# A change to a kernel

A Trainium2 kernel in Tile. Each change is traced through the code before it is run; then its result is given, and at the end why.

## The kernel

This version passes the check below. Parts that the changes do not touch are left out, as marked.

~~~python
from contextlib import ExitStack
import math
import concourse.bass as bass
import concourse.tile as tile
from concourse import mybir
from concourse.masks import make_identity
from concourse._compat import with_exitstack
F32 = mybir.dt.float32
F32R = mybir.dt.float32r
I32 = mybir.dt.int32
BF16 = mybir.dt.bfloat16
AF = mybir.ActivationFunctionType
ALU = mybir.AluOpType
P = 128
class EdgePlan:
    def __init__(self, n_nodes, n_tiles, n_free, nb):
        per_node = 1.0 + n_free / n_nodes
        def edge_of(node, sign):
            q = min(node, n_nodes) / n_nodes
            return node * per_node + sign * (4.0 * math.sqrt(n_free * q * (1.0 - q)) + 1.0)
        self.window = []
        for j in range(n_tiles):
# ... lines 23 to 30 left out
        self.blocks = [[b for b in range(nb) if lo < (b + 1) * P and hi > b * P] for lo, hi in self.window]
class Plan:
    class Op:
        pass
    def __init__(self, buffers):
        self.buffers, self.ops = dict(buffers), []
    def op(self, engine, us, fn, after=(), take=(), give=(), lag=0.08, rank=None, order=False):
        o = Plan.Op()
        o.engine, o.us, o.fn, o.take, o.give, o.lag, o.rank = engine, us, fn, list(take), list(give), lag, rank
        if engine == "PE":
            o.lag = max(lag, 0.25)
        o.after = [(a, a.us if order and a.engine == engine else a.us + (0.0 if a.engine == engine == "PE" else a.lag))
                   for a in after if a is not None]
        o.n, o.at, o.nexts = len(self.ops), None, []
        for a, _ in o.after:
            a.nexts.append(o)
        self.ops.append(o)
        return o
    def emit(self):
        for o in reversed(self.ops):
            o.tail = o.us + o.lag + max((b.tail for b in o.nexts), default=0.0)
        order = self.times()
        for o in order:
            if o.fn:
                o.fn()
    def times(self):
        left, order, t = list(self.ops), [], 0.0
# ... lines 58 to 88 left out
def gnn_layer(ctx, tc, x, edges, w_self, w_rel, w_ffn1, w_ffn2, rows_in, bf1_in, out, n_edges):
    nc = tc.nc
    N, D = out.shape
    R = w_rel.shape[0]
    F = w_ffn1.shape[1]
    NT = edges.shape[2]
    NB = -(-N // P)
    NP = NB * P
    KD = D // P
    KF = F // P
    EPS = 1e-5
    ep = EdgePlan(N, NT, n_edges - N, NB)
    plan = ep.blocks
    NC = R * NB
    HOTS = 4
    OUTER = (0, NB - 1)
    tiles_of = {b: [j for j in range(NT) if plan[j] == [b]] for b in OUTER}
    outer = [(b, tiles_of[b][0], len(tiles_of[b])) for b in OUTER]
    def window(b, j):
        return max(ep.window[j][0], b * P), min(ep.window[j][1], (b + 1) * P)
    PE, DVE, ACT = mybir.EngineType.PE, mybir.EngineType.DVE, mybir.EngineType.Activation
    const = ctx.enter_context(tc.tile_pool(name="const", bufs=1))
    work = ctx.enter_context(tc.tile_pool(name="work", bufs=2))
    dram = ctx.enter_context(tc.tile_pool(name="dram", bufs=1, space=bass.MemoryType.DRAM))
    ps = ctx.enter_context(tc.tile_pool(name="ps", bufs=4, space=bass.MemoryType.PSUM))
    ps_acc = ctx.enter_context(tc.tile_pool(name="ps_acc", bufs=3, space=bass.MemoryType.PSUM))
    ps_one = ctx.enter_context(tc.tile_pool(name="ps_one", bufs=1, space=bass.MemoryType.PSUM))
    early_stack = ctx.enter_context(ExitStack())
    early = early_stack.enter_context(tc.tile_pool(name="early", bufs=1))
    xs = const.tile([P, NB, D], F32, name="xs")
    brel_bc = early.tile([P, R * D], F32, name="brel_bc")
    rows = const.tile([P, 6 * D], F32, name="rows")
    ed = const.tile([P, 4, NT], I32, name="ed")
    ws_sb = const.tile([P, KD, D], F32, name="ws_sb")
    bf1 = const.tile([P, KF], F32, name="bf1")
    w1_sb = const.tile([P, KD, F], F32, name="w1_sb")
    w2_sb = const.tile([P, KF, D], F32, name="w2_sb")
    def load_x(b0, b1):
        nc.sync.dma_start(xs[:, b0:b1, :], x[b0 * P:b1 * P, :].rearrange("(b p) d -> p b d", p=P))
    def load_wr(r, ks=((0, KD),)):
        wr_sb.setdefault(r, None)
        if wr_sb[r] is None:
            wr_sb[r] = early.tile([P, KD, D], F32, tag="wr", name=f"wr_{r}", bufs=2)
        for k0, k1 in ks:
            nc.sync.dma_start(wr_sb[r][:, k0:k1, :],
                              w_rel[r, k0 * P:k1 * P, :].rearrange("(k p) n -> p k n", p=P))
    wr_sb = {}
    def load_rows(to, n0, n1):
        nc.sync.dma_start(to, bass.AP(tensor=rows_in.tensor, offset=rows_in.offset + n0,
                                      ap=[[0, P], [1, n1 - n0]]))
    load_x(0, 1)
# ... lines 140 to 144 left out
    load_rows(brel_bc[:, :D], 0, D)
    load_x(3, NB)
    nc.sync.dma_start(ed, edges)
    load_rows(brel_bc[:, D:], D, R * D)
    load_wr(1)
    load_rows(rows, R * D, (R + 6) * D)
    def later_loads(r):
        if r == 0:
            load_wr(2)
            nc.sync.dma_start(ws_sb, w_self.rearrange("(k p) n -> p k n", p=P))
            nc.sync.dma_start(bf1, bf1_in)
        if r == 1:
            load_wr(3)
            nc.sync.dma_start(w1_sb, w_ffn1.rearrange("(k p) f -> p k f", p=P))
        if r == 2:
            nc.sync.dma_start(w2_sb, w_ffn2.rearrange("(k p) n -> p k n", p=P))
    bself_bc, g1_bc, b1_bc, g2_bc, b2_bc, bf2_bc = (
        rows[:, i * D:(i + 1) * D] for i in range(6))
    zeros = const.tile([P, D], BF16, name="zeros")
    nc.vector.memset(zeros, 0.0)
    ident = const.tile([P, P], F32, name="ident")
    make_identity(nc, ident)
    ones = const.tile([P, 1], F32, name="ones")
    nc.vector.memset(ones, 1.0)
    gelu_of = const.tile([P, 1], F32, name="gelu_of")
    half = const.tile([P, 1], F32, name="half")
    nc.vector.memset(half, -0.5)
    rs_col = const.tile([P, 1], F32, name="rs_col")
    nc.vector.memset(rs_col, -8192.0)
    node_row = const.tile([P, NP], F32, name="node_row")
    nc.gpsimd.iota(node_row, pattern=[[1, NP]], base=0, channel_multiplier=0,
                   allow_small_or_imprecise_dtypes=True)
    def variance(in_, name):
        st = work.tile([P, 6], F32, tag="bn", name=f"st_{name}", bufs=HOTS)
        nc.vector.bn_stats(st, in_)
        return aggregate(st, name)
    def aggregate(st, name):
        mv = work.tile([P, 2], F32, tag="mv", name=f"mv_{name}", bufs=HOTS)
        nc.vector.bn_aggr(mv, st)
        t = work.tile([P, 3], F32, tag="rs", name=f"rs_{name}", bufs=HOTS)
        nc.vector.tensor_scalar(t[:, 0:1], mv[:, 1:2], EPS, None, op0=ALU.add)
        return mv[:, 0:1], t
    RS = -8192.0
    def rsqrt_pow(t, scale):
        v, y = t[:, 0:1], t[:, 1:2]
        nc.gpsimd.tensor_tensor(y, v, half, op=ALU.pow)
        if scale:
            nc.gpsimd.tensor_tensor(y, y, rs_col, op=ALU.mult)
        return y
    def turn(in_, name, n=KD):
        p = ps.tile([P, KD, P], F32, tag="ps", name=f"tp_{name}")
        for k in range(n):
            nc.tensor.transpose(p[:, k, :], in_[:, k * P:(k + 1) * P], ident)
        return p
    def transposed(dest, in_, i, name):
        n = dest.shape[1]
        nc.scalar.copy(dest[:, :, i * P:(i + 1) * P], turn(in_, name, n)[:, :n, :])
    z = const.tile([P, NB, D], F32, name="z")
    hT = const.tile([P, KD, NP], F32, tag="T", name="hT")
    def pre_norm(i, mean, t):
        rstd = rsqrt_pow(t, False)
        nb_ = work.tile([P, 1], F32, tag="nb", name=f"nb_{i}", bufs=4)
        nc.vector.tensor_scalar(nb_, mean, rstd, -1.0, op0=ALU.mult, op1=ALU.mult)
        for c in (slice(0, D // 2), slice(D // 2, D)) if i == 0 else (slice(0, D),):
            nc.scalar.activation(z[:, i, c], xs[:, i, c], AF.Relu, bias=nb_, scale=rstd)
    table = dram.tile([R * NP, D], F32, name="table")
    KEPT = 5
    kept = {}
    def table_rows(r, i, between=None):
        p = ps.tile([P, D], F32, tag="ps", name=f"pt_{r}_{i}")
        for k in range(KD):
            if k == KD // 2 and between:
                between()
            nc.tensor.matmul(p, hT[:, k, i * P:(i + 1) * P], wr_sb[r][:, k, :],
                             start=(k == 0), stop=(k == KD - 1))
        c = r * NB + i
        if c >= NC - KEPT:
            m = kept[c] = const.tile([P, D], F32, name=f"m_{c}")
        else:
            m = early.tile([P, D], F32, tag="msg", name=f"m_{c}", bufs=3)
        nc.vector.tensor_add(m, p, brel_bc[:, r * D:(r + 1) * D])
        row0 = r * NP + i * P
        nc.sync.dma_start(table[row0:row0 + P, :], m)
    def self_part(i):
        p = []
        def half_of(k0):
            if k0 == 0:
                p.append(ps.tile([P, D], F32, tag="ps", name=f"pz_{i}"))
            for k in range(k0, k0 + KD // 2):
                nc.tensor.matmul(p[0], hT[:, k, i * P:(i + 1) * P], ws_sb[:, k, :],
                                 start=(k == 0), stop=(k == KD - 1))
        def added():
            nc.vector.tensor_add(z[:, i, :], p[0], z[:, i, :])
        def keep():
            nc.sync.dma_start(z_kept[i * P:(i + 1) * P, :], z[:, i, :])
        return (lambda: half_of(0)), (lambda: half_of(KD // 2)), added, keep
    z_kept = dram.tile([NP, D], F32, name="z_kept")
    fl = const.tile([P, 3, NT], F32, name="fl")
    src_f, dst_f, typ_f = fl[:, 0, :], fl[:, 1, :], fl[:, 2, :]
    wgt = ed[:, 3, :].bitcast(F32)
    row_i = const.tile([P, NT], I32, name="row_i")
    n_out = const.tile([1, 1], I32, name="n_out")
    lim = early.tile([P, 4, NT], F32, name="lim")
# ... lines 248 to 251 left out
    def set_limits(a):
        j0 = 0
        for j in range(1, NT + 1):
            if j == NT or limits[j][a] != limits[j0][a]:
                nc.gpsimd.memset(lim[:, a, j0:j], float(limits[j0][a]))
                j0 = j
    def edge_columns():
        nc.vector.scalar_tensor_tensor(row_i, typ_f, float(NP), src_f, op0=ALU.mult, op1=ALU.add)
    def count_outside():
        nc.vector.tensor_tensor(lim[:, 0, :], dst_f, lim[:, 0, :], op=ALU.is_lt)
        nc.vector.tensor_tensor(lim[:, 1, :], dst_f, lim[:, 1, :], op=ALU.is_ge)
        nc.vector.tensor_scalar(lim[:, 3, :], lim[:, 2, :], float(ep.width), None, op0=ALU.is_ge)
        nc.vector.tensor_scalar(lim[:, 2, :], lim[:, 2, :], 0.0, None, op0=ALU.is_lt)
        cnt = const.tile([P, 1], F32, name="cnt")
        nc.vector.reduce_sum(cnt, lim.rearrange("p a t -> p (a t)"), axis=mybir.AxisListType.X)
        def total():
            pcnt = ps.tile([P, D], F32, tag="ps", name="pcnt")
            nc.tensor.matmul(pcnt[0:1, 0:1], cnt, ones, start=True, stop=True)
            nc.vector.tensor_copy(n_out, pcnt[0:1, 0:1])
        return total
    NE = sum(n for _, _, n in outer)
    GW = D // NC
    outer_tiles = [(b, j) for b, j0, n in outer for j in range(j0, j0 + n)]
    bank_of = []
    for b, j in outer_tiles:
        lo, hi = window(b, j)
        if not bank_of or bank_of[-1][0] != b or hi - bank_of[-1][1] > GW:
            bank_of.append([b, lo, hi])
        else:
            bank_of.append(bank_of[-1])
            bank_of[-1][2] = hi
    key = early.tile([P, 3, NE], F32, name="key")
    sums_w = {}
    key_row = early.tile([P, GW * NC], F32, name="key_row")
    nc.gpsimd.iota(key_row, pattern=[[1, GW * NC]], base=0, channel_multiplier=0,
                   allow_small_or_imprecise_dtypes=True)
    w2 = early.tile([P, 2, NE], F32R, name="w2")
    def outer_columns():
# ... lines 290 to 292 left out
        for b, j0, n in outer:
            to, at = slice(k, k + n), slice(j0, j0 + n)
            nc.vector.tensor_scalar(ki[:, 0, to], ed[:, 0, at], P - 1, None, op0=ALU.bitwise_and)
            nc.vector.tensor_scalar(ki[:, 1, to], ed[:, 0, at], 7, None, op0=ALU.logical_shift_right)
            nc.vector.tensor_scalar(key[:, 2, to], lim[:, 0, at], float(b * P), None, op0=ALU.max)
            nc.vector.tensor_sub(key[:, 2, to], dst_f[:, at], key[:, 2, to])
            nc.vector.tensor_copy(w2[:, 0, to], wgt[:, at])
# ... lines 300 to 311 left out
    def empty_bank(k):
        b, n0, n1 = bank_of[k]
        p, t = bank[-1], early.tile([P, D], F32, tag="sum", name=f"sum_{b}_{n0}", bufs=3)
        if b not in sums_w:
            sums_w[b] = const.tile([P, NC, P], F32, name=f"sums_w{b}")
# ... lines 317 to 333 left out
    def first_of_bank(k):
        return k == 0 or bank_of[k - 1] is not bank_of[k]
    def outer_hots(k0, n):
        oh = early.tile([P, 2, P], F32, tag="os", name=f"os_{k0}", bufs=2)
        ohw = early.tile([P, 2, 2, P], F32R, tag="ohw", name=f"ohw_{k0}", bufs=OH)
# ... lines 339 to 341 left out
        for k in range(k0, k0 + n):
# ... lines 343 to 349 left out
            ow = early.tile([P, GW * NC], F32R, tag="od", name=f"od_{k}", bufs=OD)
# ... lines 351 to 354 left out
    def outer_sums(k0, n, ohw, ows):
        for k, ow in zip(range(k0, k0 + n), ows):
# ... lines 357 to 359 left out
            if first_of_bank(k):
                bank.append(ps_acc.tile([P, D], F32, tag="acc", name=f"bank_{k}"))
# ... lines 362 to 368 left out
    rdeg = const.tile([P, NB], F32, name="rdeg")
    W = ep.width
    starts = early.tile([P, -(-NT // 8), 8], F32, name="starts")
    nc.gpsimd.iota(starts, pattern=[[ep.s8, -(-NT // 8)], [ep.s1, 8]], base=ep.base, channel_multiplier=0,
                   allow_small_or_imprecise_dtypes=True)
    dst_mod = const.tile([P, NT], F32, name="dst_mod")
    mod_i = early.tile([P, NT], I32, name="mod_i")
    def degree_columns():
        nc.vector.tensor_sub(lim[:, 2, :], dst_f, starts.rearrange("p a b -> p (a b)")[:, :NT])
        rel = early.tile([P, NT], BF16, name="rel")
        nc.vector.tensor_copy(rel, lim[:, 2, :])
        row_w = const.tile([P, W], BF16, name="row_w")
        nc.vector.tensor_copy(row_w, node_row[:, :W])
        w3 = const.tile([P, NT, 3], BF16, name="w3")
        rest = early.tile([P, NT], F32, name="rest")
# ... lines 384 to 390 left out
    def degree_hots(j0, nj, rel, row_w, w3):
        oc = work.tile([P, nj, W], BF16, tag="oc", name=f"oc_{j0}", bufs=HOTS)
        nc.vector.tensor_tensor(oc, rel[:, j0:j0 + nj].unsqueeze(2).to_broadcast([P, nj, W]),
                                row_w.unsqueeze(1).to_broadcast([P, nj, W]), op=ALU.is_equal)
        return j0, nj, oc, w3
    pdeg = {}
    def degree_sums(j0, nj, oc, w3):
        for j in range(j0, j0 + nj):
            s = ep.starts[j]
            lo, hi = max(s, 0), min(s + W, NP)
            for q in range(lo // D, (hi - 1) // D + 1):
                a, z_ = max(lo, q * D), min(hi, (q + 1) * D)
                if q not in pdeg:
                    pool, tag = (ps_one, "one") if q == 0 else (ps, "ps")
                    pdeg[q] = pool.tile([P, D], F32, tag=tag, name=f"pdeg_{q}")
                    nc.tensor.matmul(pdeg[q][:3, :], zeros[:, :3], zeros, start=True, stop=False)
                last = j == NT - 1 or ep.starts[j + 1] >= (q + 1) * D
                nc.tensor.matmul(pdeg[q][:3, a - q * D:z_ - q * D], w3[:, j, :], oc[:, j - j0, a - s:z_ - s],
                                 start=False, stop=last)
    dg = const.tile([3, NP], F32, name="dg")
    def degree_end():
        for q, p in pdeg.items():
            n = min(D, NP - q * D)
            nc.vector.tensor_copy(dg[:, q * D:q * D + n], p[:3, :n])
        def spread_rows():
            pr = ps.tile([P, D], F32, tag="ps", name="pr")
            for b in range(NB):
                nc.tensor.matmul(pr[:, b:b + 1], dg[:, b * P:(b + 1) * P], ones[:3, :], start=True, stop=True)
            nc.vector.tensor_scalar(rdeg, pr[:, :NB], 1.0, None, op0=ALU.max)
            nc.vector.reciprocal(rdeg, rdeg)
        return spread_rows
    def rsqrt_steps(box, first):
        def col(j):
            return box["t"][:, j:j + 1]
        def guess():
            v, y = col(0), col(1)
            nc.vector.tensor_scalar(y.bitcast(I32), v.bitcast(I32), 1, None, op0=ALU.logical_shift_right)
            nc.vector.tensor_scalar(y.bitcast(I32), y.bitcast(I32), -1.0, float(0x5F3759DF),
                                    op0=ALU.mult, op1=ALU.add)
        def improve(three):
            v, y, a = col(0), col(1), col(2)
            nc.vector.scalar_tensor_tensor(a, y, v, y, op0=ALU.mult, op1=ALU.mult)
            nc.vector.scalar_tensor_tensor(y, a, three, y, op0=ALU.subtract, op1=ALU.mult)
        return [("r0", "DVE", 0.36, guess, [first])] + [
            (f"r{i + 1}", "DVE", 0.40, lambda three=three: improve(three), [f"r{i}"])
            for i, three in enumerate((3.0, 12.0, 768.0))]
    def first_norm(zi, name, got, pool_pow=False):
        def stats_():
            got["st"] = work.tile([P, 6], F32, tag="bn", name=f"st_z{name}", bufs=HOTS)
            nc.vector.bn_stats(got["st"], zi)
        def mean_():
            got["mean"], got["t"] = aggregate(got["st"], f"z{name}")
        def centred():
            got["a"] = edge.tile([P, D], F32, tag="ow", name=f"za_{name}", bufs=OW)
            nc.vector.scalar_tensor_tensor(got["a"], zi, got["mean"], g1_bc, op0=ALU.subtract, op1=ALU.mult)
        def scaled():
            got["x1"] = edge.tile([P, D], F32, tag="ow", name=f"x1_{name}", bufs=OW)
            nc.vector.scalar_tensor_tensor(got["x1"], got["a"], got["t"][:, 1:2], b1_bc, op0=ALU.mult, op1=ALU.add)
        def bias():
            nc.vector.tensor_add(zi, got["x1"], bf2_bc)
        rs = [("r3", "POOL", 1.2, lambda: rsqrt_pow(got["t"], True), ["mean"])] if pool_pow else \
            rsqrt_steps(got, "mean")
        return [("st", "DVE", 0.68, stats_, []), ("mean", "DVE", 0.36, mean_, ["st"])] + rs + [
            ("a", "DVE", 0.70, centred, ["mean"]), ("x1", "DVE", 0.72, scaled, ["a", "r3"]),
            ("bias", "DVE", 0.66, bias, ["x1"])]
    def feed_forward(x1T_b, box, members, name, halves=False):
        H = 5 * D // 8
        nn = members[-1][0].stop
        pus = {}
        def up(f):
            pu = pus[f] = ps.tile([P, D], F32, tag="ps", name=f"pu_{name}_{f}")
            for k in range(KD):
                nc.tensor.matmul(pu[:, :nn], w1_sb[:, k, f * P:(f + 1) * P], x1T_b[:, k, :nn],
                                 start=(k == 0), stop=(k == KD - 1))
        def act(f):
            nc.scalar.activation(box["gT"][:, f, :nn], pus[f][:, :nn], AF.Gelu, bias=bf1[:, f:f + 1])
        def down(i):
            at, zi, xi, store = members[i]
            n = at.stop - at.start
            cols = [slice(0, H), slice(H, D)] if halves else [slice(0, D)]
            po, got = {}, {}
            def part(h, f0, f1):
                c = cols[h]
                w = c.stop - c.start
                if f0 == 0:
                    po[h] = ps.tile([P, D], F32, tag="ps", name=f"po_{name}_{i}_{h}")
                for f in range(f0, f1):
                    nc.tensor.matmul(po[h][:n, :w], box["gT"][:, f, at], w2_sb[:, f, c],
                                     start=(f == 0), stop=(f == KF - 1))
            def summed(h):
                c = cols[h]
                if h == 0:
                    got["y"] = edge.tile([P, D], F32, tag="ow", name=f"y_{name}_{i}", bufs=OW)
                    got["st"] = work.tile([P, 2, 6], F32, tag="bn", name=f"st_y{name}_{i}", bufs=HOTS)
                    if n < P:
                        nc.vector.tensor_copy(got["y"], zi)
                nc.vector.tensor_add(got["y"][:n, c], po[h][:n, :c.stop - c.start], zi[:n, c])
            def stats_(h):
                nc.vector.bn_stats(got["st"][:, h, :], got["y"][:, cols[h]])
            def mean_():
                got["mean"], got["t"] = aggregate(got["st"][:, :len(cols), :], f"y{name}_{i}")
            def centred():
                got["a"] = edge.tile([P, D], F32, tag="ow", name=f"ya_{name}_{i}", bufs=OW)
                nc.vector.scalar_tensor_tensor(got["a"], got["y"], got["mean"], g2_bc,
                                               op0=ALU.subtract, op1=ALU.mult)
            def scaled():
                for c in cols:
                    nc.vector.scalar_tensor_tensor(got["y"][:, c], got["a"][:, c], got["t"][:, 1:2], xi[:, c],
                                                   op0=ALU.mult, op1=ALU.add)
                    store(got["y"], c)
            n_f = 2 * len(cols)
            parts = [(h, f, f + n_f, n_f * 0.87 * (cols[h].stop - cols[h].start) / D, lambda h=h, f=f: part(h, f, f + n_f))
                     for h in range(len(cols)) for f in range(0, KF, n_f)]
            norm = []
            for h in range(len(cols)):
                w = (cols[h].stop - cols[h].start) / D
                norm.append((f"y{h}", "DVE", 0.66 * w + (0.5 if n < P else 0.0), lambda h=h: summed(h),
                             [f"po{h}", "z"] + ([f"y{h - 1}"] if h else [])))
                norm.append((f"st{h}", "DVE", 0.70 * w, lambda h=h: stats_(h), [f"y{h}"]))
            norm.append(("mean", "DVE", 0.36, mean_, [f"st{h}" for h in range(len(cols))]))
            norm += rsqrt_steps(got, "mean")
            norm.append(("a", "DVE", 0.70, centred, ["mean"]))
            norm.append(("scaled", "DVE", 0.72, scaled, ["a", "r3"]))
            norm.append(("stored", "SP", 0.0, None, ["scaled"]))
            return parts, norm
        return [(lambda f=f: up(f), lambda f=f: act(f)) for f in range(KF)], [down(i) for i in range(len(members))]
    def store_block(b, o, c):
        n = min(P, N - b * P)
        whole = n if n == P else n // 16 * 16
        nc.sync.dma_start(out[b * P:b * P + whole, c], o[:whole, c])
        if whole < n:
            nc.scalar.dma_start(out[b * P + whole:N, c], o[whole:n, c])
    DG = 27
    MS = 7
    OD = 7
    OH = 4
    WARM = 13
    HL = 6
    LO = 5
    OHS = 5
    OW = 6
    GT = 2
    GATHER = 1.35
    KEEP = 6.0
    LA = 5
    chunks = [(j0, min(DG, NT - j0)) for j0 in range(0, NT, DG)]
    groups, k = [], 0
    for _, _, n in outer:
        groups += [(k + a, min(2, n - a)) for a in range(0, n, 2)]
        k += n
    with tc.manual_schedule(engines={PE, DVE, ACT, mybir.EngineType.Pool}):
        stats = variance(xs[:, 0, :], "x0")
        def next_norm(i):
            nonlocal stats
            if i < NB:
                pre_norm(i, *stats)
            if i + 1 < NB:
                stats = variance(xs[:, i + 1, :], f"x{i + 1}")
        warm = ps_one.tile([P, D], F32, tag="one", name="warm")
        for _ in range(WARM):
            nc.tensor.matmul(warm, zeros[:, :P], zeros, start=True, stop=True)
        next_norm(0)
        hots, hots_1, made = [], [], 0
        for k in (0, 2):
            transposed(hT[:, k:k + 2], z[:, 0, k * P:(k + 2) * P], 0, f"h0_{k}")
        next_norm(1)
        set_limits(0)
        for r in range(R):
            for i in range(NB):
                def next_transposed():
                    transposed(hT, z[:, i + 1, :], i + 1, f"h{i + 1}")
                    next_norm(i + 2)
                table_rows(r, i, next_transposed if r == 0 and i + 1 < NB else None)
                while hots_1:
                    outer_sums(*hots_1.pop(0))
                if (r, i) == (0, 2):
                    outer_columns()
                for _ in range(2):
                    if (r, i) >= (0, 2) and groups:
                        hots_1.append(outer_hots(*groups.pop(0)))
                if (r, i) == (0, NB - 1):
                    set_limits(1)
                if (r, i) == (1, 0):
# ... lines 574 to 583 left out
                if hots and (r, i) > (2, 2):
                    degree_sums(*hots.pop(0))
                if r >= 2 and i > 0 and made < len(chunks):
                    hots.append(degree_hots(*chunks[made], *cols))
                    made += 1
                if (r, i) == (2, NB - 1):
                    total_outside = count_outside()
            later_loads(r)
# ... lines 592 to 595 left out
        spread_rows = degree_end()
    early_stack.close()
    edge = ctx.enter_context(tc.tile_pool(name="edge", bufs=3))
    x1T = const.tile([P, KD, NP], F32, tag="T", name="x1T")
    of_sum = {}
    for j in range(NT):
        if len(plan[j]) > 1 or plan[j][0] not in OUTER:
            of_sum.setdefault(tuple(plan[j]), []).append(j)
    order_of = sorted(of_sum, key=lambda bs: (not set(bs) & set(OUTER), -bs[0] if set(bs) & set(OUTER) else bs))
    inner = [b for b in range(NB) if b not in OUTER]
    together = [[OUTER[1]], [OUTER[0]]] + [[b] for b in inner]
    place = {b: i for i, b in enumerate(b for bs in together for b in bs)}
    G = 4
    todo = Plan(dict(ms=MS, hi=HL, lo=LO, oh=OHS, tr=LA, ps=4, acc=3, one=1, ow=2 * OW, gT=2 * GT))
    op = todo.op
    at_ = {}
    turned_down = op("PE", 0.3, lambda: at_.update(spread=spread_rows()), rank=(2, 0.5), take=["ps"])
    spread = op("DVE", 0.5, None, after=[turned_down], give=["ps"], rank=(0.6,))
    def read_outside():
        at_["outside"] = nc.values_load(n_out[0:1, 0:1], min_val=0, max_val=2 * P * NT)
    own = {}
    for n, b in enumerate((OUTER[1], inner[-1], OUTER[0], inner[0], inner[1])):
        first, second, added, kept_ = self_part(b)
        rank = (2, (0, 1, 3, 5, 6)[n])
        s = op("PE", 1.735, first, take=["ps"], rank=rank)
        s = op("PE", 1.735, second, after=[s], lag=0.25, rank=rank)
        s = op("DVE", 0.68, added, after=[s], give=["ps"], rank=(0.6,))
        own[b] = op("SP", 0.1, kept_, after=[s], lag=KEEP, rank=(0, 0))
    acc = {}
    adds = {b: [] for b in range(NB)}
    def gather(j, ms):
        ms[j] = edge.tile([P, D], F32, tag="ms", name=f"ms_{j}", bufs=MS)
        nc.gpsimd.indirect_dma_start(
            out=ms[j], out_offset=None, in_=table[:, :],
            in_offset=bass.IndirectOffsetOnAxis(ap=row_i[:, j:j + 1], axis=0))
    def high(j, ms, hi):
        hi[j] = edge.tile([P, D], F32R, tag="hi", name=f"hi_{j}", bufs=HL)
        nc.scalar.activation(hi[j], ms[j], AF.Copy, scale=wgt[:, j:j + 1])
    def low(j, ms, hi, lo):
        lo[j] = edge.tile([P, D], F32R, tag="lo", name=f"lo_{j}", bufs=LO)
        nc.vector.scalar_tensor_tensor(lo[j], ms[j], wgt[:, j:j + 1], hi[j].bitcast(F32),
                                       op0=ALU.mult, op1=ALU.subtract)
    def edge_hots(bs, j, ng, ohs):
        ohs[0] = edge.tile([P, G, P], F32R, tag="oh", name=f"oh_{j}", bufs=OHS)
        d, row = (dst_f, node_row[:, bs[0] * P:(bs[0] + 1) * P]) if len(bs) == 1 else (dst_mod, node_row[:, :P])
        nc.vector.tensor_tensor(
            ohs[0][:, :ng, :], d[:, j:j + ng].unsqueeze(2).to_broadcast([P, ng, P]),
            row.unsqueeze(1).to_broadcast([P, ng, P]), op=ALU.is_equal)
    def edge_sum(bs, j, k, ohs, hi, lo):
        tiles = of_sum[bs]
        if j == tiles[0]:
            acc[bs] = ps_acc.tile([P, D], F32, tag="acc", name=f"acc{bs[0]}_{len(bs)}")
        nc.tensor.matmul(acc[bs], ohs[0][:, k, :], hi[j], start=(j == tiles[0]), stop=False)
        nc.tensor.matmul(acc[bs], ohs[0][:, k, :], lo[j], start=False, stop=(j == tiles[-1]))
    def add_to(b, of, rows_):
        nc.vector.scalar_tensor_tensor(z[rows_, b, :], of()[rows_, :], rdeg[rows_, b:b + 1], z[rows_, b, :],
                                       op0=ALU.mult, op1=ALU.add)
    H = P // 2
    ms, hi, lo = {}, {}, {}
    g_last, n = None, 0
    for bs in order_of:
        tiles = of_sum[bs]
        m = None
        for k, j in enumerate(tiles):
            rank = (0, n)
            if k % G == 0:
                ng, ohs = min(G, len(tiles) - k), [None]
                hots_op = op("DVE", 0.17 * ng + 0.03, lambda bs=bs, j=j, ng=ng, ohs=ohs: edge_hots(bs, j, ng, ohs),
                             take=["oh"], rank=(0.5, n))
            g_last = op("POOL", GATHER, lambda j=j: gather(j, ms), after=[g_last], take=["ms"], lag=2.6, order=True,
                        rank=rank)
            h = op("ACT", 0.69, lambda j=j: high(j, ms, hi), after=[g_last], take=["hi"], rank=rank)
            l = op("DVE", 0.70, lambda j=j: low(j, ms, hi, lo), after=[h], take=["lo"], give=["ms"], rank=rank)
            end = j == tiles[-1]
            m = op("PE", 0.47, lambda bs=bs, j=j, k=k, ohs=ohs: edge_sum(bs, j, k % G, ohs, hi, lo),
                   after=[h, l, hots_op, m], take=["acc"] if k == 0 else [],
                   give=["hi", "lo"] + (["oh"] if end or k % G == G - 1 else []), lag=0.25, rank=rank)
            n += 1
        for q, b in enumerate(bs):
            half_ = slice(0, P) if len(bs) == 1 else slice(H, P) if q == 0 else slice(0, H)
            m = op("DVE", 0.72, lambda b=b, bs=bs, half_=half_: add_to(b, lambda: acc[bs], half_),
                   after=[m, spread, own[b]], give=["acc"] if b == bs[-1] else [], rank=(1, n))
            adds[b].append(m)
    def chunk_load(c, q):
        kept[c] = edge.tile([P, D], F32, tag="tr", name=f"tr_{c}_{q}", bufs=LA)
        nc.sync.dma_start(kept[c], table[c * P:(c + 1) * P, :])
    def chunk_sum(b, c, i):
        if i == 0:
            acc[b,] = ps_one.tile([P, D], F32, tag="one", name=f"acc{b}")
        nc.tensor.matmul(acc[b,], sums_w[b][:, c, :], kept[c], start=(i == 0), stop=(i == NC - 1))
    first_pass = list(range(NC - KEPT, NC)) + list(range(NC - KEPT))
    second_pass = first_pass[:-LA - 1:-1] + first_pass[:-LA]
    m = ld = None
    c_ready = {}
    for q, b in enumerate((OUTER[1], OUTER[0])):
        chunks_ = second_pass if q else first_pass
        for i, c in enumerate(chunks_):
            stays = c >= NC - KEPT
            again = i < LA if q else i >= NC - LA
            if not stays and not (q and again):
                ld = op("SP", 0.3, lambda c=c, q=q: chunk_load(c, q), after=[ld], take=["tr"], lag=4.5, order=True,
                        rank=(0, i))
                c_ready[c] = ld
            m = op("PE", 0.87, lambda b=b, c=c, i=i: chunk_sum(b, c, i), after=[m, c_ready.get(c)],
                   take=["one"] if i == 0 else [], give=[] if stays or (again and not q) else ["tr"], lag=0.25,
                   rank=(2, 2 + 2 * q + 0.01 * i))
            if (q, i) == (0, 8):
                t = op("PE", 0.1, lambda: total_outside(), after=[m], take=["ps"], give=["ps"], lag=2.0, rank=(2, 2.085))
            if (q, i) == (0, 16):
                op("PE", 0.1, read_outside, after=[t, m], rank=(2, 2.165))
        adds[b].append(op("DVE", 0.72, lambda b=b: add_to(b, lambda: acc[b,], slice(0, P)),
                          after=[m, spread, own[b]], give=["one"], rank=(1, n)))
    turned = {}
    sums_done = {}
    for b in range(NB):
        got, dep = {}, adds[b]
        steps = first_norm(z[:, b, :], b, got, pool_pow=(b == inner[-1]))
        made = {}
        for name, eng, us, fn, needs in steps:
            made[name] = op(eng, us, fn, after=[made[a] for a in needs] if needs else dep,
                            take=["ow"] * (2 if name in ("a", "x1") else 0),
                            give=["ow"] * {"x1": 2, "bias": 1}.get(name, 0), rank=None)
        p = [None]
        t = op("PE", 0.46, lambda got=got, p=p, b=b: p.__setitem__(0, turn(got["x1"], f"x1_{b}")),
               after=[made["x1"]], take=["ps"], give=["ow"], rank=(3,))
        turned[b] = op("ACT", 0.62, lambda p=p, b=b: nc.scalar.copy(x1T[:, :, place[b] * P:(place[b] + 1) * P], p[0]),
                       after=[t], give=["ps"], rank=None)
        sums_done[b] = made["bias"]
    d_last = None
    for blocks in together:
        members, n = [], 0
        last = blocks == together[-1]
        for b in blocks:
            nb_ = min(P, N - b * P)
            members.append((slice(n, n + nb_), z[:, b, :], xs[:, b, :], lambda o, c, b=b: store_block(b, o, c)))
            n += nb_
        at = place[blocks[0]] * P
        box = {}
        def new_gT(box=box, name=blocks[0]):
            box["gT"] = edge.tile([P, KF, P], F32, tag="gT", name=f"gT_{name}", bufs=GT)
        ups, downs = feed_forward(x1T[:, :, at:at + len(blocks) * P], box, members, blocks[0], halves=last)
        gel = []
        for f, (up, act) in enumerate(ups):
            d_last = op("PE", 1.66 if len(blocks) > 1 else 0.89,
                        (lambda up=up, new_gT=new_gT: (new_gT(), up())) if f == 0 else up,
                        after=[turned[b] for b in blocks] + [d_last], take=["ps"] + (["gT"] * 2 if f == 0 else []),
                        rank=None)
            gel.append(op("ACT", 0.46 if len(blocks) > 1 else 0.37, act, after=[d_last], give=["ps"], rank=None))
        for i, (parts, norm) in enumerate(downs):
            made, d = {}, None
            for h, f0, f1, us, fn in parts:
                d = op("PE", us, fn, after=gel[f0:f1] + [d], take=["ps"] if f0 == 0 else [],
                       give=["gT"] * (2 // len(downs)) if f1 == KF and h == parts[-1][0] else [], rank=None)
                made[f"po{h}"] = d
            made["z"] = sums_done[blocks[i]]
            for name, eng, us, fn, needs in norm:
                made[name] = op(eng, us, fn, after=[made[a] for a in needs],
                                take=["ow"] * (2 if name in ("y0", "a") else 0),
                                give=["ps"] if name[0] == "y" else ["ow"] * 4 if name == "stored" else [], rank=None)
    with tc.manual_schedule(engines={PE, DVE, ACT, mybir.EngineType.Pool, mybir.EngineType.SP}):
        todo.emit()
    with tc.If(at_["outside"] > 0):
        NG = N // NB
        dg = const.tile([P, NB], F32, name="dg_all")
        nc.vector.memset(dg, 0.0)
        nc.vector.memset(z, 0.0)
        with tc.For_i(0, NT, 1) as j:
            gi = const.tile([P, 1], I32, name="gi")
            nc.vector.tensor_copy(gi, row_i[:, bass.ds(j, 1)])
            gw = const.tile([P, 2], F32, name="gw")
            nc.vector.tensor_copy(gw[:, 0:1], dst_f[:, bass.ds(j, 1)])
            nc.vector.tensor_copy(gw[:, 1:2], wgt[:, bass.ds(j, 1)])
            gm = edge.tile([P, D], F32, tag="ow", name="gm", bufs=OW)
            nc.gpsimd.indirect_dma_start(
                out=gm, out_offset=None, in_=table[:, :],
                in_offset=bass.IndirectOffsetOnAxis(ap=gi[:, 0:1], axis=0))
            go = const.tile([P, NP], F32, tag="T", name="go")
            nc.vector.tensor_scalar(go, node_row, gw[:, 0:1], gw[:, 1:2],
                                    op0=ALU.is_equal, op1=ALU.mult)
            pd = ps.tile([P, D], F32, tag="ps", name="pd")
            for b in range(NB):
                pg = ps_one.tile([P, D], F32, tag="one", name=f"pg{b}")
                nc.tensor.matmul(pg[:NG], go[:, b * NG:(b + 1) * NG], gm, start=True, stop=True)
                nc.vector.tensor_add(z[:NG, b, :], z[:NG, b, :], pg[:NG])
                nc.tensor.matmul(pd[:NG, b:b + 1], go[:, b * NG:(b + 1) * NG], ones, start=True, stop=True)
            nc.vector.tensor_add(dg[:NG], dg[:NG], pd[:NG, :NB])
        nc.vector.tensor_scalar(dg, dg, 1.0, None, op0=ALU.max)
        nc.vector.reciprocal(dg, dg)
        with tc.For_i(0, NB, 1) as b:
            zb = edge.tile([P, D], F32, tag="ms", name="zb", bufs=MS)
            nc.sync.dma_start(zb, z_kept[bass.ds(b * NG, P), :])
            xb = edge.tile([P, D], F32, tag="ms", name="xb", bufs=MS)
            nc.sync.dma_start(xb, x[bass.ds(b * NG, P), :])
            nc.vector.tensor_add(xb, xb, b2_bc)
            rd = work.tile([P, 1], F32, tag="rd", name="rd")
            nc.vector.tensor_copy(rd, dg[:, bass.ds(b, 1)])
            ext = edge.tile([P, D], F32, tag="ms", name="ext", bufs=MS)
            nc.vector.tensor_copy(ext, z[:, bass.ds(b, 1), :].rearrange("p b d -> p (b d)"))
            nc.vector.scalar_tensor_tensor(zb, ext, rd, zb, op0=ALU.mult, op1=ALU.add)
            got = {}
            for _, _, _, step, _ in first_norm(zb, "again", got):
                step()
            x1T = const.tile([P, KD, NP], F32, tag="T", name="x1T_again")
            transposed(x1T, got["x1"], 0, "x1_again")
            box = {"gT": edge.tile([P, KF, P], F32, tag="gT", name="gT_again", bufs=GT)}
            ups, downs = feed_forward(
                x1T[:, :, :P], box,
                [(slice(0, P), zb, xb, lambda o, c: nc.sync.dma_start(out[bass.ds(b * NG, NG), :], o[:NG]))], "again")
            for up, act in ups:
                up()
                act()
            for parts, norm in downs:
                for *_, step in parts:
                    step()
# ... lines 810 to 812 left out
_WS = ["L0_gnn_W_self", "L0_gnn_W_rel", "L0_gnn_W_ffn1", "L0_gnn_W_ffn2"]
_ROWS = ["L0_gnn_b_rel", "L0_gnn_b_self", "L0_gnn_ln1_g", "L0_gnn_ln1_b", "L0_gnn_ln2_g",
         "L0_gnn_ln2_b", "L0_gnn_b_ffn2"]
_OUTS = [((625, 512), "float32")]
def kernel(**inputs):
# ... lines 818 to 825 left out
    def tiled(v, fill):
        v = _np.concatenate([v, _np.full(nt * P - n_edges, fill, v.dtype)])
        return v.reshape(nt, P).T
# ... lines 829 to 835 left out
    for name, v in [("x", x), ("edges", edges), *((k, a[k]) for k in _WS), ("rows", rows), ("bf1", bf1)]:
        arrays[f"in_{name}_dram"] = v
        args.append(nc.dram_tensor(f"in_{name}_dram", v.shape, mybir.dt.from_np(v.dtype), kind="ExternalInput").ap())
    for i, (shape, dtype) in enumerate(_OUTS):
        dt = mybir.dt.from_np(_np.dtype(dtype))
        args.append(nc.dram_tensor(f"out_{i}_dram", shape, dt, kind="ExternalOutput").ap())
# ... lines 842 to 846 left out
~~~

## The check

Each version is built for the chip and then run in the instruction-level simulator with its race detector on. The run must end, and the outputs must be finite and agree with the reference within bounds. A version can fail by a data race, a semaphore race, a deadlock, NaN or inf, wrong values, a read of memory that it has not written, or a refusal by the build. The simulator fills memory that was never written with NaN and refuses most reads of bytes that still belong to an earlier tile. Tile gives a tile its slot at its first write; tiles of one tag take their slots in the order in which the code first writes them, while other ready work may be reordered; a deadlock over slots is found when the kernel is built.

## Change 1, to the kernel above

~~~diff
--- before.py
+++ after.py
@@ -196,11 +196,11 @@
         for k in range(n):
             nc.tensor.transpose(p[:, k, :], in_[:, k * P:(k + 1) * P], ident)
         return p
-    def transposed(dest, in_, i, name):
+    def transposed(dest, in_, name):
         n = dest.shape[1]
-        nc.scalar.copy(dest[:, :, i * P:(i + 1) * P], turn(in_, name, n)[:, :n, :])
+        nc.scalar.copy(dest, turn(in_, name, n)[:, :n, :])
     z = const.tile([P, NB, D], F32, name="z")
-    hT = const.tile([P, KD, NP], F32, tag="T", name="hT")
+    hT = [const.tile([P, KD, P], F32, tag="T", name=f"hT_{b}", bufs=NB) for b in range(NB)]
     def pre_norm(i, mean, t):
         rstd = rsqrt_pow(t, False)
         nb_ = work.tile([P, 1], F32, tag="nb", name=f"nb_{i}", bufs=4)
@@ -215,7 +215,7 @@
         for k in range(KD):
             if k == KD // 2 and between:
                 between()
-            nc.tensor.matmul(p, hT[:, k, i * P:(i + 1) * P], wr_sb[r][:, k, :],
+            nc.tensor.matmul(p, hT[i][:, k, :], wr_sb[r][:, k, :],
                              start=(k == 0), stop=(k == KD - 1))
         c = r * NB + i
         if c >= NC - KEPT:
@@ -231,7 +231,7 @@
             if k0 == 0:
                 p.append(ps.tile([P, D], F32, tag="ps", name=f"pz_{i}"))
             for k in range(k0, k0 + KD // 2):
-                nc.tensor.matmul(p[0], hT[:, k, i * P:(i + 1) * P], ws_sb[:, k, :],
+                nc.tensor.matmul(p[0], hT[i][:, k, :], ws_sb[:, k, :],
                                  start=(k == 0), stop=(k == KD - 1))
         def added():
             nc.vector.tensor_add(z[:, i, :], p[0], z[:, i, :])
@@ -460,7 +460,7 @@
         def up(f):
             pu = pus[f] = ps.tile([P, D], F32, tag="ps", name=f"pu_{name}_{f}")
             for k in range(KD):
-                nc.tensor.matmul(pu[:, :nn], w1_sb[:, k, f * P:(f + 1) * P], x1T_b[:, k, :nn],
+                nc.tensor.matmul(pu[:, :nn], w1_sb[:, k, f * P:(f + 1) * P], x1T_b()[:, k, :nn],
                                  start=(k == 0), stop=(k == KD - 1))
         def act(f):
             nc.scalar.activation(box["gT"][:, f, :nn], pus[f][:, :nn], AF.Gelu, bias=bf1[:, f:f + 1])
@@ -532,6 +532,7 @@
     GT = 2
     GATHER = 1.35
     KEEP = 6.0
+    SLACK = 1.2
     LA = 5
     chunks = [(j0, min(DG, NT - j0)) for j0 in range(0, NT, DG)]
     groups, k = [], 0
@@ -552,13 +553,13 @@
         next_norm(0)
         hots, hots_1, made = [], [], 0
         for k in (0, 2):
-            transposed(hT[:, k:k + 2], z[:, 0, k * P:(k + 2) * P], 0, f"h0_{k}")
+            transposed(hT[0][:, k:k + 2, :], z[:, 0, k * P:(k + 2) * P], f"h0_{k}")
         next_norm(1)
         set_limits(0)
         for r in range(R):
             for i in range(NB):
                 def next_transposed():
-                    transposed(hT, z[:, i + 1, :], i + 1, f"h{i + 1}")
+                    transposed(hT[i + 1], z[:, i + 1, :], f"h{i + 1}")
                     next_norm(i + 2)
                 table_rows(r, i, next_transposed if r == 0 and i + 1 < NB else None)
                 while hots_1:
@@ -596,7 +597,6 @@
         spread_rows = degree_end()
     early_stack.close()
     edge = ctx.enter_context(tc.tile_pool(name="edge", bufs=3))
-    x1T = const.tile([P, KD, NP], F32, tag="T", name="x1T")
     of_sum = {}
     for j in range(NT):
         if len(plan[j]) > 1 or plan[j][0] not in OUTER:
@@ -604,9 +604,8 @@
     order_of = sorted(of_sum, key=lambda bs: (not set(bs) & set(OUTER), -bs[0] if set(bs) & set(OUTER) else bs))
     inner = [b for b in range(NB) if b not in OUTER]
     together = [[OUTER[1]], [OUTER[0]]] + [[b] for b in inner]
-    place = {b: i for i, b in enumerate(b for bs in together for b in bs)}
     G = 4
-    todo = Plan(dict(ms=MS, hi=HL, lo=LO, oh=OHS, tr=LA, ps=4, acc=3, one=1, ow=2 * OW, gT=2 * GT))
+    todo = Plan(dict(ms=MS, hi=HL, lo=LO, oh=OHS, tr=LA, ps=4, acc=3, one=1, ow=2 * OW, gT=2 * GT, T=0))
     op = todo.op
     at_ = {}
     turned_down = op("PE", 0.3, lambda: at_.update(spread=spread_rows()), rank=(2, 0.5), take=["ps"])
@@ -616,9 +615,9 @@
     own = {}
     for n, b in enumerate((OUTER[1], inner[-1], OUTER[0], inner[0], inner[1])):
         first, second, added, kept_ = self_part(b)
-        rank = (2, (0, 1, 3, 5, 6)[n])
+        rank = (2, (0, 1, 3, 4.085, 6)[n])
         s = op("PE", 1.735, first, take=["ps"], rank=rank)
-        s = op("PE", 1.735, second, after=[s], lag=0.25, rank=rank)
+        s = op("PE", 1.735, second, after=[s], give=["T"], lag=0.25, rank=rank)
         s = op("DVE", 0.68, added, after=[s], give=["ps"], rank=(0.6,))
         own[b] = op("SP", 0.1, kept_, after=[s], lag=KEEP, rank=(0, 0))
     acc = {}
@@ -665,7 +664,7 @@
             g_last = op("POOL", GATHER, lambda j=j: gather(j, ms), after=[g_last], take=["ms"], lag=2.6, order=True,
                         rank=rank)
             h = op("ACT", 0.69, lambda j=j: high(j, ms, hi), after=[g_last], take=["hi"], rank=rank)
-            l = op("DVE", 0.70, lambda j=j: low(j, ms, hi, lo), after=[h], take=["lo"], give=["ms"], rank=rank)
+            l = op("DVE", 0.70, lambda j=j: low(j, ms, hi, lo), after=[h], take=["lo"], give=["ms"], lag=SLACK, rank=rank)
             end = j == tiles[-1]
             m = op("PE", 0.47, lambda bs=bs, j=j, k=k, ohs=ohs: edge_sum(bs, j, k % G, ohs, hi, lo),
                    after=[h, l, hots_op, m], take=["acc"] if k == 0 else [],
@@ -693,7 +692,7 @@
             stays = c >= NC - KEPT
             again = i < LA if q else i >= NC - LA
             if not stays and not (q and again):
-                ld = op("SP", 0.3, lambda c=c, q=q: chunk_load(c, q), after=[ld], take=["tr"], lag=4.5, order=True,
+                ld = op("SP", 0.3, lambda c=c, q=q: chunk_load(c, q), after=[ld], take=["tr"], lag=5.5, order=True,
                         rank=(0, i))
                 c_ready[c] = ld
             m = op("PE", 0.87, lambda b=b, c=c, i=i: chunk_sum(b, c, i), after=[m, c_ready.get(c)],
@@ -707,6 +706,10 @@
                           after=[m, spread, own[b]], give=["one"], rank=(1, n)))
     turned = {}
     sums_done = {}
+    x1T = {}
+    def copy_turned(p, b):
+        x1T[b] = const.tile([P, KD, P], F32, tag="T", name=f"x1T_{b}", bufs=NB)
+        nc.scalar.copy(x1T[b], p[0])
     for b in range(NB):
         got, dep = {}, adds[b]
         steps = first_norm(z[:, b, :], b, got, pool_pow=(b == inner[-1]))
@@ -717,9 +720,8 @@
                             give=["ow"] * {"x1": 2, "bias": 1}.get(name, 0), rank=None)
         p = [None]
         t = op("PE", 0.46, lambda got=got, p=p, b=b: p.__setitem__(0, turn(got["x1"], f"x1_{b}")),
-               after=[made["x1"]], take=["ps"], give=["ow"], rank=(3,))
-        turned[b] = op("ACT", 0.62, lambda p=p, b=b: nc.scalar.copy(x1T[:, :, place[b] * P:(place[b] + 1) * P], p[0]),
-                       after=[t], give=["ps"], rank=None)
+               after=[made["x1"]], take=["ps"], give=["ow"], rank=(1,))
+        turned[b] = op("ACT", 0.62, lambda p=p, b=b: copy_turned(p, b), after=[t], take=["T"], give=["ps"], rank=None)
         sums_done[b] = made["bias"]
     d_last = None
     for blocks in together:
@@ -729,17 +731,16 @@
             nb_ = min(P, N - b * P)
             members.append((slice(n, n + nb_), z[:, b, :], xs[:, b, :], lambda o, c, b=b: store_block(b, o, c)))
             n += nb_
-        at = place[blocks[0]] * P
         box = {}
         def new_gT(box=box, name=blocks[0]):
             box["gT"] = edge.tile([P, KF, P], F32, tag="gT", name=f"gT_{name}", bufs=GT)
-        ups, downs = feed_forward(x1T[:, :, at:at + len(blocks) * P], box, members, blocks[0], halves=last)
+        ups, downs = feed_forward(lambda b=blocks[0]: x1T[b], box, members, blocks[0], halves=last)
         gel = []
         for f, (up, act) in enumerate(ups):
             d_last = op("PE", 1.66 if len(blocks) > 1 else 0.89,
                         (lambda up=up, new_gT=new_gT: (new_gT(), up())) if f == 0 else up,
                         after=[turned[b] for b in blocks] + [d_last], take=["ps"] + (["gT"] * 2 if f == 0 else []),
-                        rank=None)
+                        give=["T"] if f == KF - 1 else [], rank=None)
             gel.append(op("ACT", 0.46 if len(blocks) > 1 else 0.37, act, after=[d_last], give=["ps"], rank=None))
         for i, (parts, norm) in enumerate(downs):
             made, d = {}, None
@@ -769,7 +770,7 @@
             nc.gpsimd.indirect_dma_start(
                 out=gm, out_offset=None, in_=table[:, :],
                 in_offset=bass.IndirectOffsetOnAxis(ap=gi[:, 0:1], axis=0))
-            go = const.tile([P, NP], F32, tag="T", name="go")
+            go = edge.tile([P, NP], F32, tag="gT", name="go", bufs=GT)
             nc.vector.tensor_scalar(go, node_row, gw[:, 0:1], gw[:, 1:2],
                                     op0=ALU.is_equal, op1=ALU.mult)
             pd = ps.tile([P, D], F32, tag="ps", name="pd")
@@ -795,11 +796,11 @@
             got = {}
             for _, _, _, step, _ in first_norm(zb, "again", got):
                 step()
-            x1T = const.tile([P, KD, NP], F32, tag="T", name="x1T_again")
-            transposed(x1T, got["x1"], 0, "x1_again")
+            x1T_ = const.tile([P, KD, P], F32, tag="T", name="x1T_again", bufs=NB)
+            transposed(x1T_, got["x1"], "x1_again")
             box = {"gT": edge.tile([P, KF, P], F32, tag="gT", name="gT_again", bufs=GT)}
             ups, downs = feed_forward(
-                x1T[:, :, :P], box,
+                lambda: x1T_, box,
                 [(slice(0, P), zb, xb, lambda o, c: nc.sync.dma_start(out[bass.ds(b * NG, NG), :], o[:NG]))], "again")
             for up, act in ups:
                 up()
~~~

### Trace

1. The hunks, in order.
 - `transposed` loses `i` and copies into the whole `dest`.
 - `hT` becomes a list of NB tiles `[P, KD, P]`, tag "T", `bufs=NB`, pool `const`.
 - `table_rows` and `self_part` read `hT[i][:, k, :]`.
 - `up` calls `x1T_b()`.
 - `SLACK = 1.2` is added, later used as the lag of `low`.
 - The first transposes write `hT[0][:, k:k+2, :]` and `hT[i + 1]`.
 - The whole `x1T` tile and `place` go away; the plan gains the counter `T=0`.
 - The fourth `self_part` rank becomes 4.085, and `second` gives "T".
 - The `chunk_load` lag becomes 5.5.
 - `copy_turned` allocates `x1T[b]`; the turn rank becomes `(1,)`; the ACT copy takes "T".
 - The last `up` of a block gives "T"; `at` is removed.
 - `go` moves to pool `edge`, tag "gT"; `x1T_again` shrinks and is bound to `x1T_`.

2. Sizes. The output shape gives N=625 and D=512, so NB=5, NP=640, KD=4. The old slot of tag "T" was 4·640·4 = 10240 bytes per partition. The new tag has 5 slots of 4·128·4 = 2048 bytes, again 10240. `go` needs 640·4 = 2560 bytes and shares a tag with `[P, KF, P]` F32, that is 512·KF bytes. A slot is the larger of the two, so the tag grows only if KF is below 5. F is not printed, but `range(0, KF, n_f)` with `n_f = 4` for the halved block makes KF a multiple of 4, because `gel[f0:f1]` and `f1 == KF` must meet. At KF=4 growth would be 512 bytes for each of two slots, while the other gT users stay the same. Growth is small or none.

3. `transposed` by hand. First call: `dest = hT[0][:, 0:2, :]`, `dest.shape[1]` = 2, and `turn` transposes two blocks of `z[:, 0, 0:256]` into `p[:, 0:2, :]`. The copy is `[P, 2, P]` to `[P, 2, P]`. Second call: k=2 writes `hT[0][:, 2:4, :]`. Together they cover all four k. For `hT[i + 1]`, n is 4 and the copy covers 512 values, one PSUM bank, read by ScalarE, which the Trainium skill's PSUM page allows. Every shape matches.

4. Are the parts of `hT` written before they are read? In round r=0, `table_rows(0, 0)` reads `hT[0]`, written above. Its `between` writes `hT[1]`, and i=3 writes `hT[4]`. `table_rows(0, 4)` reads `hT[4]` with no `between`. Later r only read. First writes therefore come in the order 0, 1, 2, 3, 4 into five slots, and nothing must be freed in between. The two halves of `hT[0]` are one tile. Closed.

5. Who frees the slots for `x1T`? The last reader of `hT[b]` is `second` of `self_part(b)`, k=2 and 3. `s = op("PE", 1.735, second, after=[s], give=["T"], ...)` gives one unit there, which is where the real tile dies. Five gives come from self parts. Each `copy_turned` takes one, and each block's last `up`, f = KF-1, gives one back. Totals: 5 takes against 10 gives.

6. Can the plan stick with count 0? Suppose four `turn` ops hold all four "ps" units and the ACT copies wait for "T", while a `first` needs "ps". `turn` of block b follows `made["x1"]`, which follows `adds[b]`. Each `add_to` in it is `after=[m, spread, own[b]]`, and `own[b]` follows `added`, which follows `second` of the same block. So whenever m blocks have reached `turn`, at least m units of "T" were given. No copy can wait on a unit that a later self part must give. The new rank `(1,)`, ahead of the self parts at `(2, ...)`, therefore cannot create the cycle. How `times` stores a counter of 0 is left out; the printed uses are plain give and take.

7. Does the real slot allocation follow the same count? A slot comes from the free ones. At the first copy, block 4 for instance, `hT[4]` has had its last reader placed earlier on PE, as `own[4]` orders it. A fifth copy needs a fifth free slot: its own `hT[b]` is freed by the same argument. The writes to tag "T" in the emitted code are the ACT copies, in emission order, and `copy_turned` creates the tile right beside its first write, so creation and write orders agree. Would a strict rotation from slot 0 be worse? The first copy would then want `hT[0]`'s slot, whose self part has rank `(2, 3)`. That self part needs only "ps" and never a copy that waits behind. PE work placed ahead of it and waiting on the copy, directly or through work behind the copy in the fixed ACT order, would be the danger, yet chunk sums for block 4 at rank 2.0 to 2.19 with loads of lag 5.5 leave self parts at 3 and above room on PE. The described rule is a free pool, so this stays a small residual.

8. `x1T` readers. `feed_forward(lambda b=blocks[0]: x1T[b], ...)` binds b by default and looks it up when `up` is emitted. `up` is `after=[turned[b] for b in blocks]`, so the dictionary entry exists. Every list in `together` has one block, thus `x1T_b()[:, k, :nn]` with nn=128, or 625-512 = 113 for block 4, stays within the tile. The copy writes all 128 columns from `p[0]`. Closed by those lines.

9. Is the name `x1T` shadowed? The fallback now assigns `x1T_`, so the function-level dictionary is not rebound. Its `lambda: x1T_` is called within the same body, after `transposed(x1T_, got["x1"], "x1_again")`, whose shape is 4 by 128. `place` and the outer `at` have no printed use left; `down` has its own `at`.

10. `go` under tag "gT". It is `[P, 640]` F32; DVE writes it whole, and PE reads `go[:, b * NG:(b + 1) * NG]` with NG=125, the last slice ending at 625. The gT tiles of the main part have had all their readers emitted before the `If`, so a slot can be had. Inside the second loop `gT_again` follows the last reader of `go`. Tile's dependencies cover both. The slot wait in the loop is on readers that do not depend on a newer gT tile.

11. Ranks and lags. Rank 4.085 lies between chunk sums i=8 (4.08) and i=9 (4.09) of the second pass. That accumulation is in the `one` bank, `self_part` in a "ps" bank, so a `start` there clears no bits of the chunk sum: the Trainium skill's PSUM page bounds the clear to the bank written. Lags of 1.2 and 5.5 alter only modelled times; real waits come from tile dependencies. The counters "ps", "ow", "ms" and "tr" keep their gives and takes, and `turn` still gives one "ow" after its reader.

12. Weighing. No race, shape fault or unwritten read was found. The riskiest new access is the ACT copy into `x1T[b]` over a slot of `hT`; the chain `second`, `added`, `own[b]`, `adds[b]`, `turn` closes it. What remains is a slot deadlock from the reordered emission, which the "T" counter is shaped to prevent. The forecast is a pass.

Verdict before the run: it passes the check (chance of passing: 88 in 100).

### Result

The version passed the check. It also gave the right result on a Trainium2 chip.

## Why change 1 passed

A near version deadlocked:

~~~text
DeadlockException: Deadlock detected!
Tile x1T_1300 (needed by I-1863, InstTensorCopy from kernel.py::722) is waiting for a slot of tag 'T' of pool 'const' (bufs=1); all of that tag's slots are held by hT_114.
Tile ms_71_1924 (needed by I-1927, InstDMACopy from kernel.py::629) is waiting for a slot of tag 'ms' of pool 'edge' (bufs=7); all of that tag's slots are held by ms_64_1825, ms_65_1838, ms_66_1855, ms_67_1868, ms_68_1881, ms_69_1897, ms_70_1911.
Tile tr_8_1_1917 (needed by I-1918, InstDMACopy from kernel.py::682) is waiting for a slot of tag 'tr' of pool 'edge' (bufs=5); all of that tag's slots are held by tr_3_1_1765, tr_4_1_1780, tr_5_1_1874, tr_6_1_1890, tr_7_1_1904.
[cut]
~~~

From that version to this one (the hunks that bear on the fault; 6 others are left out):

~~~diff
--- before.py
+++ after.py
@@ -197,9 +197,9 @@
             nc.tensor.transpose(p[:, k, :], in_[:, k * P:(k + 1) * P], ident)
         return p
-    def transposed(dest, in_, i, name):
+    def transposed(dest, in_, name):
         n = dest.shape[1]
-        nc.scalar.copy(dest[:, :, i * P:(i + 1) * P], turn(in_, name, n)[:, :n, :])
+        nc.scalar.copy(dest, turn(in_, name, n)[:, :n, :])
     z = const.tile([P, NB, D], F32, name="z")
-    hT = const.tile([P, KD, NP], F32, tag="T", name="hT")
+    hT = [const.tile([P, KD, P], F32, tag="T", name=f"hT_{b}", bufs=NB) for b in range(NB)]
     def pre_norm(i, mean, t):
         rstd = rsqrt_pow(t, False)
@@ -232,5 +232,5 @@
                 p.append(ps.tile([P, D], F32, tag="ps", name=f"pz_{i}"))
             for k in range(k0, k0 + KD // 2):
-                nc.tensor.matmul(p[0], hT[:, k, i * P:(i + 1) * P], ws_sb[:, k, :],
+                nc.tensor.matmul(p[0], hT[i][:, k, :], ws_sb[:, k, :],
                                  start=(k == 0), stop=(k == KD - 1))
         def added():
@@ -598,5 +598,4 @@
     early_stack.close()
     edge = ctx.enter_context(tc.tile_pool(name="edge", bufs=3))
-    x1T = const.tile([P, KD, NP], F32, tag="T", name="x1T")
     of_sum = {}
     for j in range(NT):
@@ -606,7 +605,6 @@
     inner = [b for b in range(NB) if b not in OUTER]
     together = [[OUTER[1]], [OUTER[0]]] + [[b] for b in inner]
-    place = {b: i for i, b in enumerate(b for bs in together for b in bs)}
     G = 4
-    todo = Plan(dict(ms=MS, hi=HL, lo=LO, oh=OHS, tr=LA, ps=4, acc=3, one=1, ow=2 * OW, gT=2 * GT))
+    todo = Plan(dict(ms=MS, hi=HL, lo=LO, oh=OHS, tr=LA, ps=4, acc=3, one=1, ow=2 * OW, gT=2 * GT, T=0))
     op = todo.op
     at_ = {}
@@ -620,5 +618,5 @@
         rank = (2, (0, 1, 3, 4.085, 6)[n])
         s = op("PE", 1.735, first, take=["ps"], rank=rank)
-        s = op("PE", 1.735, second, after=[s], lag=0.25, rank=rank)
+        s = op("PE", 1.735, second, after=[s], give=["T"], lag=0.25, rank=rank)
         s = op("DVE", 0.68, added, after=[s], give=["ps"], rank=(0.6,))
         own[b] = op("SP", 0.1, kept_, after=[s], lag=KEEP, rank=(0, 0))
@@ -709,4 +707,8 @@
     turned = {}
     sums_done = {}
+    x1T = {}
+    def copy_turned(p, b):
+        x1T[b] = const.tile([P, KD, P], F32, tag="T", name=f"x1T_{b}", bufs=NB)
+        nc.scalar.copy(x1T[b], p[0])
     for b in range(NB):
         got, dep = {}, adds[b]
@@ -720,6 +722,5 @@
         t = op("PE", 0.46, lambda got=got, p=p, b=b: p.__setitem__(0, turn(got["x1"], f"x1_{b}")),
                after=[made["x1"]], take=["ps"], give=["ow"], rank=(1,))
-        turned[b] = op("ACT", 0.62, lambda p=p, b=b: nc.scalar.copy(x1T[:, :, place[b] * P:(place[b] + 1) * P], p[0]),
-                       after=[t], give=["ps"], rank=None)
+        turned[b] = op("ACT", 0.62, lambda p=p, b=b: copy_turned(p, b), after=[t], take=["T"], give=["ps"], rank=None)
         sums_done[b] = made["bias"]
     d_last = None
@@ -731,9 +732,8 @@
             members.append((slice(n, n + nb_), z[:, b, :], xs[:, b, :], lambda o, c, b=b: store_block(b, o, c)))
             n += nb_
-        at = place[blocks[0]] * P
         box = {}
         def new_gT(box=box, name=blocks[0]):
             box["gT"] = edge.tile([P, KF, P], F32, tag="gT", name=f"gT_{name}", bufs=GT)
-        ups, downs = feed_forward(x1T[:, :, at:at + len(blocks) * P], box, members, blocks[0], halves=last)
+        ups, downs = feed_forward(lambda b=blocks[0]: x1T[b], box, members, blocks[0], halves=last)
         gel = []
         for f, (up, act) in enumerate(ups):
@@ -741,5 +741,5 @@
                         (lambda up=up, new_gT=new_gT: (new_gT(), up())) if f == 0 else up,
                         after=[turned[b] for b in blocks] + [d_last], take=["ps"] + (["gT"] * 2 if f == 0 else []),
-                        rank=None)
+                        give=["T"] if f == KF - 1 else [], rank=None)
             gel.append(op("ACT", 0.46 if len(blocks) > 1 else 0.37, act, after=[d_last], give=["ps"], rank=None))
         for i, (parts, norm) in enumerate(downs):
~~~

The easiest place to break is the first ScalarE copy of a turned block, which reuses memory of `hT`. Each block now has its own tile of tag "T" with `bufs=NB`, and `second` carries `give=["T"]` while the copy carries `take=["T"]` from a counter that starts at 0. Block b reaches `turn` only through `adds[b]`, `own[b]`, `added` and `second`, so its own `hT[b]` is already past its last reader.

The near version also had `rank=(1,)` on the turn, but one `hT` with `bufs=1` and no counter. Its message says `x1T_1300` waits for the slot of 'T' held by `hT_114`. That slot is free only after all five self parts, the last ranked 6, while one block's chain is enough to place the copy. Likely a `high` stood behind the waiting copy in the fixed ACT order, and an edge sum that waits for that `high` stood ahead of a remaining self part in the fixed PE order; the message does not name that pair. The full 'ms' and 'tr' tags are likely stalls behind it.

The rule, one slot held until the tile's last reader, fits the message and the check's text, though neither states when a slot is freed. In the original kernel `rank=(3,)`, behind the self parts at `(2, ...)`, likely protected the same single tile.

The trace in hindsight. The forecast was right. Step 6 decided it: "whenever m blocks have reached `turn`, at least m units of "T" were given" holds for outer and inner blocks, since every `add_to` waits for `own[b]`. The recounts agree: 5 slots of 2048 bytes make 10240, 5 takes stand against 10 gives, and 4.085 lies between 4.08 and 4.09. Step 11 is too narrow where it says that the lags "alter only modelled times": `emit` runs the ops in the order that `times` returns, so a lag can also move work in the emitted order. Step 6 left the handling of a zero counter in `times` open, and step 7 rested its strict-rotation case on a guess about room on PE. The result settles that the emitted order builds and finishes; it does not show which slot each tile received.

To carry over. When a tile that takes over another's slot can be written earlier in a fixed engine order, check that every reader of the old tile is placed before any work on its engine that waits for the new one, directly or through work behind the new one's write in a fixed engine order. Splitting the tile per block helps if each block's write already follows the last read of an equal number of old tiles.
